# A change to a kernel

A Trainium2 kernel in raw Bass. Each change is traced through the code before it is run; then its result is given, and at the end why.

## The reference

~~~python
import numpy as np
import jax
import jax.numpy as jnp
def _softmax(x, axis=-1):
    return jax.nn.softmax(x, axis=axis)
def _gelu(x):
    return jax.nn.gelu(x, approximate=True)
def _silu(x):
    return jax.nn.silu(x)
def _sigmoid(x):
    return jax.nn.sigmoid(x)
def _layernorm(x, axis=-1, eps=1e-05):
    m = jnp.mean(x, axis=axis, keepdims=True)
    v = jnp.var(x, axis=axis, keepdims=True)
    return (x - m) / jnp.sqrt(v + eps)
def _scatter_add(tgt, idx, src, axis=0):
    return tgt.at[idx].add(src)
def _segment_sum(src, seg, n):
    return jax.ops.segment_sum(src, seg, n)
kernel_name = 'mk_rec_standalone_d1_rec_r8_6679c5'
def setup_inputs(seed: int=0):
    np.random.seed(seed)
    _w = jnp.asarray
    def _rec_inputs():
        import jax
        import jax.numpy as jnp
        _rk = jax.random.key(seed)
        r_x = 0.00021031 + 1.00007 * jax.random.normal(jax.random.fold_in(_rk, 1), (2048, 64, 128), jnp.float32)
        return r_x
    r_x = _rec_inputs()
    def _L0_rec_setup():
        import jax, jax.numpy as jnp
        import numpy as np
        NUM_FEATURES = 64
        _IU, _JU = np.triu_indices(NUM_FEATURES, k=1)
        key = jax.random.key(seed)
        x = jax.random.normal(key, (512, NUM_FEATURES, 128), dtype=jnp.float32)
        return {'x': x}
    _L0_rec_all = _L0_rec_setup()
    _L0_rec_in = {k: v for k, v in _L0_rec_all.items() if k in ()}
    del _L0_rec_all
    return {'r_x': r_x}
def reference(r_x):
    import jax
    import jax.numpy as jnp
    def _L0_rec_ref(x):
        import jax, jax.numpy as jnp
        import numpy as np
        NUM_FEATURES = 64
        _IU, _JU = np.triu_indices(NUM_FEATURES, k=1)
        gram = jnp.einsum('bfd,bgd->bfg', x, x)
        return gram[:, _IU, _JU]
    y = _L0_rec_ref(r_x)
    return y
_drawn_inputs = setup_inputs
def setup_inputs(seed=0):
    import zlib
    import numpy as np
    out = dict(_drawn_inputs(seed))
    spreads = {}
    factors = {}
    for name, (base, spread) in spreads.items():
        noise = np.random.default_rng([zlib.crc32(name.encode()), seed]).standard_normal(out[name].shape)
        drawn = base * np.exp(spread * noise) if base else spread * noise
        out[name] = jnp.asarray(drawn.astype(out[name].dtype))
    for name, factor in factors.items():
        out[name] = (out[name] * factor).astype(out[name].dtype)
    return out
~~~

## The kernel

This version passes the check below.

~~~python
def build(nc, x, out):
    import concourse.mybir as mybir
    from contextlib import ExitStack
    fp32 = mybir.dt.float32
    ALU = mybir.AluOpType
    P = 128
    BLK = 32
    B, F, D = x.shape
    NOUT = out.shape[1]
    HF = F // 2
    FPP = 8
    UB = P * FPP // F
    TH = FPP // 2
    UNITS = B // UB
    PAIRS = UB // 2
    GU = BLK // PAIRS
    GROUPS = UNITS // GU
    SG = 4
    SU = SG * GU
    STORES = GROUPS // SG
    XS, TS, XTS, QS = 8, 4, 8, 2
    BODY = QS * SU
    TURNS = UNITS // BODY
    BG = BODY // GU
    assert BODY % XS == BODY % XTS == 0 and UNITS == TURNS * BODY
    N0 = sum(F - 1 - i for i in range(HF))
    N1 = NOUT - N0
    UPPER = [(0, i, 2) for i in range(0, HF - 2, 2)] + [(0, HF - 2, 1), (0, HF - 1, 1)]
    LOWER = [(1, i, 2) for i in range(0, HF - 2, 2)] + [(1, HF - 2, 1)]
    BOTH = [piece for pair in zip(UPPER, LOWER) for piece in pair] + [UPPER[-1]]
    NP = len(BOTH)
    STORE_AT = 7
    x_units = x.rearrange("(u b) (g t) d -> u (b g) (t d)", b=UB, t=FPP)
    out_stores = out.rearrange("(s g b h) n -> s h b g n", g=SG, b=BLK, h=2)
    with ExitStack() as ctx:
        def sb(name, shape):
            return ctx.enter_context(nc.sbuf_tensor(name, shape, fp32))
        def sem(name):
            return ctx.enter_context(nc.semaphore(name))
        x_sb = sb("x_sb", [P, XS, FPP * D])
        xt_sb = sb("xt_sb", [P, XTS, UB * F])
        square = sb("square", [P, QS, SG, HF * F])
        upper = sb("upper", [P, QS, SG, N0])
        lower = sb("lower", [P, QS, SG, N1])
        ident = sb("ident", [P, P])
        xt_ps = ctx.enter_context(nc.psum_tensor("xt_ps", [P, TS, TH, P], fp32))
        gram_ps = ctx.enter_context(nc.psum_tensor("gram_ps", [P, BLK, F], fp32))
        ident_zeroed = sem("ident_zeroed")
        ident_ready = sem("ident_ready")
        loaded = [sem(f"loaded{s}") for s in range(XS)]
        transposed = sem("transposed")
        moved = sem("moved")
        grams = sem("grams")
        swapped = sem("swapped")
        packed = sem("packed")
        packed_early = sem("packed_early")
        packed_final = sem("packed_final")
        packed_final_low = sem("packed_final_low")
        stored = [sem(f"stored{s}") for s in range(QS)]
        block = ctx.enter_context(nc.Block())
        def known(turn):
            return isinstance(turn, int)
        def turns(eng, body):
            body(0)
            with eng.Fori(1, TURNS) as turn:
                body(turn)
        def store_half(eng, turn, s, g0, g1, half):
            p0, rows, cols = ((0, upper, slice(0, N0)), (HF, lower, slice(N0, NOUT)))[half]
            for h in range(2):
                q0 = h * F + p0
                eng.dma_start(out_stores[turn * QS + s, h, :, g0:g1, cols],
                              rows[q0:q0 + BLK, s, g0:g1, :]).then_inc(stored[s], 16)
        def pack(eng, copy, done, before, s, g0, g1, pieces, apart):
            for n, (half, i, count) in enumerate(pieces):
                rows, j0 = ((upper, 0), (lower, HF))[half]
                if before is not None:
                    eng.wait_ge(done, before + n - apart + 1)
                elif n >= apart:
                    eng.wait_ge(done, n - apart + 1)
                width = F - 1 - j0 - i
                at = sum(F - 1 - j0 - r for r in range(i))
                start = i * F + j0 + i + 1
                if count == 1:
                    src = square[:, s, g0:g1, start:start + width]
                    dst = rows[:, s, g0:g1, at:at + width]
                else:
                    src = square[:, s, g0:g1, start:start + 2 * (F + 1)].rearrange(
                        "p a (r j) -> p a r j", r=2)[:, :, :, 0:width]
                    dst = rows[:, s, g0:g1, at:at + 2 * width].rearrange("p a (r j) -> p a r j", r=2)
                copy(dst, src).then_inc(done, 1)
        @block.gpsimd
        def _(pool):
            nc.gpsimd.memset(ident[:, :], 0.0).then_inc(ident_zeroed, 1)
            pool.wait_ge(ident_zeroed, 1)
            nc.gpsimd.affine_select(out=ident[:, :], in_=ident[:, :], compare_op=ALU.not_equal, fill=1.0,
                                    base=0, pattern=[[-1, P]], channel_multiplier=1).then_inc(ident_ready, 1)
            def pack_store(turn, s):
                pool.wait_ge(swapped, (turn * QS + s + 1) * SG)
                if turn > 0:
                    pool.wait_ge(stored[s], turn * 64)
                before = None if turn == 0 and s == 0 else (turn * QS + s) * NP
                pack(pool, nc.gpsimd.tensor_copy, packed, before, s, 0, SG, BOTH, 2)
            for n in range(STORES - 1):
                pack_store(n // QS, n % QS)
        @block.sync
        def _(sp):
            def store(turn, s):
                sp.wait_ge(packed, (turn * QS + s + 1) * NP)
                for half in range(2):
                    store_half(sp, turn, s, 0, SG, half)
            def body(turn):
                for k in range(BODY):
                    if not (known(turn) and k < XS):
                        sp.wait_ge(transposed, 2 * (turn * BODY + k - XS + 1))
                    sp.dma_start(x_sb[:, k % XS, :], x_units[turn * BODY + k]).then_inc(loaded[k % XS], 16)
                    if k % SU == STORE_AT and not (known(turn) and turn == 0):
                        store(turn - 1, k // SU)
            turns(sp, body)
            t, s = TURNS - 1, QS - 1
            store(t, s - 1)
            sp.wait_ge(packed_early, NP)
            for half in range(2):
                store_half(sp, t, s, 0, SG - 1, half)
            sp.wait_ge(packed_final_low, len(LOWER))
            store_half(sp, t, s, SG - 1, SG, 1)
            sp.wait_ge(packed_final, len(UPPER))
            store_half(sp, t, s, SG - 1, SG, 0)
            for s in range(QS):
                sp.wait_ge(stored[s], 64 * (TURNS + (s == QS - 1)))
        @block.tensor
        def _(pe):
            def transpose_unit(turn, k):
                pe.wait_ge(loaded[k % XS], 16 * (turn * (BODY // XS) + k // XS + 1))
                for half in range(2):
                    k2 = 2 * k + half
                    if not (known(turn) and turn * 2 * BODY + k2 < TS):
                        pe.wait_ge(moved, turn * 2 * BODY + k2 - TS + 1)
                    for t in range(TH):
                        c = (half * TH + t) * D
                        last = nc.tensor.transpose(xt_ps[:, k2 % TS, t, :], x_sb[:, k % XS, c:c + D], ident[:, :])
                    last.then_inc(transposed, 1)
            def gram_unit(turn, k):
                pe.wait_ge(moved, 2 * (turn * BODY + k + 1))
                if k % GU == 0 and not (known(turn) and turn * BODY + k == 0):
                    pe.wait_ge(swapped, turn * BG + k // GU)
                for m in range(PAIRS):
                    for h in range(2):
                        xb = xt_sb[:, k % XTS, (2 * m + h) * F:(2 * m + h + 1) * F]
                        last = nc.tensor.matmul(gram_ps[h * F:(h + 1) * F, k % GU * PAIRS + m, :], xb, xb,
                                                start=True, stop=True)
                last.then_inc(grams, 1)
            def group(turn, g, final=False):
                if g + 1 < BG:
                    for u in range(GU):
                        transpose_unit(turn, (g + 1) * GU + u)
                elif not final:
                    for u in range(GU):
                        transpose_unit(turn + 1, u)
                for u in range(GU):
                    gram_unit(turn, g * GU + u)
            pe.wait_ge(ident_ready, 1)
            for u in range(GU):
                transpose_unit(0, u)
            for g in range(BG):
                group(0, g)
            with pe.Fori(1, TURNS - 1) as turn:
                for g in range(BG):
                    group(turn, g)
            for g in range(BG):
                group(TURNS - 1, g, final=True)
        @block.scalar
        def _(act):
            def move_half(turn, k, half):
                act.wait_ge(transposed, 2 * (turn * BODY + k) + half + 1)
                if half == 0 and not (known(turn) and turn * BODY + k < XTS):
                    act.wait_ge(grams, turn * BODY + k - XTS + 1)
                dst = xt_sb[:, k % XTS, :].rearrange("d (c t) -> d c t", t=FPP)[:, :, half * TH:(half + 1) * TH]
                nc.scalar.copy(dst, xt_ps[:, (2 * k + half) % TS, :, :].rearrange("d t c -> d c t")).then_inc(moved, 1)
            def body(turn):
                for k in range(BODY):
                    for half in range(2):
                        move_half(turn, k, half)
            turns(act, body)
            t, s = TURNS - 1, QS - 1
            act.wait_ge(swapped, GROUPS - 1)
            act.wait_ge(stored[s], t * 64)
            pack(act, nc.scalar.copy, packed_early, None, s, 0, SG - 1, BOTH, 2)
            act.wait_ge(swapped, GROUPS)
            pack(act, nc.scalar.copy, packed_final_low, None, s, SG - 1, SG, LOWER, 1)
        @block.vector
        def _(dve):
            def swap_group(turn, g):
                dve.wait_ge(grams, (turn * BG + g + 1) * GU)
                s, a = g // SG, g % SG
                if a == 0 and not (known(turn) and turn == 0):
                    dve.wait_ge(packed, (turn * QS + s - QS + 1) * NP)
                nc.vector.transpose(square[:, s, a, :].rearrange("p (i j) -> p j i", j=F),
                                    gram_ps.rearrange("p b j -> p j b")).then_inc(swapped, 1)
            def body(turn):
                for g in range(BG):
                    swap_group(turn, g)
            turns(dve, body)
            dve.wait_ge(swapped, GROUPS)
            dve.wait_ge(stored[QS - 1], (TURNS - 1) * 64)
            pack(dve, nc.vector.tensor_copy, packed_final, None, QS - 1, SG - 1, SG, UPPER, 1)
_IN = "r_x"
def kernel(**inputs):
    import numpy as np
    import concourse.bacc as bacc
    from concourse import mybir
    from concourse.bass_utils import run_bass_kernel_spmd
    a = np.ascontiguousarray(inputs[_IN])
    batches, features, _ = a.shape
    nc = bacc.Bacc("TRN2", target_bir_lowering=False, num_devices=1)
    x = nc.dram_tensor("x", a.shape, mybir.dt.float32, kind="ExternalInput").ap()
    out = nc.dram_tensor("out", (batches, features * (features - 1) // 2), mybir.dt.float32,
                         kind="ExternalOutput").ap()
    build(nc, x, out)
    r = run_bass_kernel_spmd(nc, [{"x": a}], core_ids=[0])
    return r.results[0]["out"]
~~~

## The check

Each version is built for the chip and then run in the instruction-level simulator with its race detector on. The run must end, and the outputs must be finite and agree with the reference within bounds. A version can fail by a data race, a semaphore race, a deadlock, NaN or inf, wrong values, a read of memory that it has not written, or a refusal by the build. The simulator fills memory that was never written with NaN and refuses most reads of bytes that still belong to an earlier tile.

## Change 1, to the kernel above

~~~diff
--- before.py
+++ after.py
@@ -11,6 +11,7 @@
     FPP = 8
     UB = P * FPP // F
     TH = FPP // 2
+    LU = 2
     UNITS = B // UB
     PAIRS = UB // 2
     GU = BLK // PAIRS
@@ -18,11 +19,11 @@
     SG = 4
     SU = SG * GU
     STORES = GROUPS // SG
-    XS, TS, XTS, QS = 8, 4, 8, 2
+    XS, TS, XTS, QS = 4, 4, 8, 2
     BODY = QS * SU
     TURNS = UNITS // BODY
     BG = BODY // GU
-    assert BODY % XS == BODY % XTS == 0 and UNITS == TURNS * BODY
+    assert BODY % (XS * LU) == BODY % XTS == 0 and UNITS == TURNS * BODY
     N0 = sum(F - 1 - i for i in range(HF))
     N1 = NOUT - N0
     UPPER = [(0, i, 2) for i in range(0, HF - 2, 2)] + [(0, HF - 2, 1), (0, HF - 1, 1)]
@@ -30,21 +31,21 @@
     BOTH = [piece for pair in zip(UPPER, LOWER) for piece in pair] + [UPPER[-1]]
     NP = len(BOTH)
     STORE_AT = 7
-    x_units = x.rearrange("(u b) (g t) d -> u (b g) (t d)", b=UB, t=FPP)
+    x_loads = x.rearrange("b f d -> (b f) d").rearrange("(n j p) d -> n p j d", p=P, j=LU * FPP)
     out_stores = out.rearrange("(s g b h) n -> s h b g n", g=SG, b=BLK, h=2)
     with ExitStack() as ctx:
         def sb(name, shape):
             return ctx.enter_context(nc.sbuf_tensor(name, shape, fp32))
         def sem(name):
             return ctx.enter_context(nc.semaphore(name))
-        x_sb = sb("x_sb", [P, XS, FPP * D])
+        x_sb = sb("x_sb", [P, XS, LU * FPP, D])
         xt_sb = sb("xt_sb", [P, XTS, UB * F])
         square = sb("square", [P, QS, SG, HF * F])
         upper = sb("upper", [P, QS, SG, N0])
         lower = sb("lower", [P, QS, SG, N1])
         ident = sb("ident", [P, P])
         xt_ps = ctx.enter_context(nc.psum_tensor("xt_ps", [P, TS, TH, P], fp32))
-        gram_ps = ctx.enter_context(nc.psum_tensor("gram_ps", [P, BLK, F], fp32))
+        gram_ps = ctx.enter_context(nc.psum_tensor("gram_ps", [P, GU, F, PAIRS], fp32))
         ident_zeroed = sem("ident_zeroed")
         ident_ready = sem("ident_ready")
         loaded = [sem(f"loaded{s}") for s in range(XS)]
@@ -110,12 +111,15 @@
                     store_half(sp, turn, s, 0, SG, half)
             def body(turn):
                 for k in range(BODY):
-                    if not (known(turn) and k < XS):
-                        sp.wait_ge(transposed, 2 * (turn * BODY + k - XS + 1))
-                    sp.dma_start(x_sb[:, k % XS, :], x_units[turn * BODY + k]).then_inc(loaded[k % XS], 16)
+                    n, slot = k // LU, k // LU % XS
+                    if k % LU == 0:
+                        if turn * BODY + k >= XS * LU:
+                            sp.wait_ge(transposed, 2 * (turn * BODY + k - (XS - 1) * LU))
+                        sp.dma_start(x_sb[:, slot, :, :], x_loads[turn * (BODY // LU) + n]).then_inc(loaded[slot], 16)
                     if k % SU == STORE_AT and not (known(turn) and turn == 0):
                         store(turn - 1, k // SU)
-            turns(sp, body)
+            for turn in range(TURNS):
+                body(turn)
             t, s = TURNS - 1, QS - 1
             store(t, s - 1)
             sp.wait_ge(packed_early, NP)
@@ -130,14 +134,15 @@
         @block.tensor
         def _(pe):
             def transpose_unit(turn, k):
-                pe.wait_ge(loaded[k % XS], 16 * (turn * (BODY // XS) + k // XS + 1))
+                n, slot = k // LU, k // LU % XS
+                pe.wait_ge(loaded[slot], 16 * (turn * (BODY // LU // XS) + n // XS + 1))
                 for half in range(2):
                     k2 = 2 * k + half
                     if not (known(turn) and turn * 2 * BODY + k2 < TS):
                         pe.wait_ge(moved, turn * 2 * BODY + k2 - TS + 1)
                     for t in range(TH):
-                        c = (half * TH + t) * D
-                        last = nc.tensor.transpose(xt_ps[:, k2 % TS, t, :], x_sb[:, k % XS, c:c + D], ident[:, :])
+                        j = k % LU * FPP + half * TH + t
+                        last = nc.tensor.transpose(xt_ps[:, k2 % TS, t, :], x_sb[:, slot, j, :], ident[:, :])
                     last.then_inc(transposed, 1)
             def gram_unit(turn, k):
                 pe.wait_ge(moved, 2 * (turn * BODY + k + 1))
@@ -146,7 +151,7 @@
                 for m in range(PAIRS):
                     for h in range(2):
                         xb = xt_sb[:, k % XTS, (2 * m + h) * F:(2 * m + h + 1) * F]
-                        last = nc.tensor.matmul(gram_ps[h * F:(h + 1) * F, k % GU * PAIRS + m, :], xb, xb,
+                        last = nc.tensor.matmul(gram_ps[h * F:(h + 1) * F, k % GU, :, m], xb, xb,
                                                 start=True, stop=True)
                 last.then_inc(grams, 1)
             def group(turn, g, final=False):
@@ -174,8 +179,8 @@
                 act.wait_ge(transposed, 2 * (turn * BODY + k) + half + 1)
                 if half == 0 and not (known(turn) and turn * BODY + k < XTS):
                     act.wait_ge(grams, turn * BODY + k - XTS + 1)
-                dst = xt_sb[:, k % XTS, :].rearrange("d (c t) -> d c t", t=FPP)[:, :, half * TH:(half + 1) * TH]
-                nc.scalar.copy(dst, xt_ps[:, (2 * k + half) % TS, :, :].rearrange("d t c -> d c t")).then_inc(moved, 1)
+                nc.scalar.copy(xt_sb[:, k % XTS, half * TH * P:(half + 1) * TH * P],
+                               xt_ps[:, (2 * k + half) % TS, :, :]).then_inc(moved, 1)
             def body(turn):
                 for k in range(BODY):
                     for half in range(2):
@@ -195,7 +200,7 @@
                 if a == 0 and not (known(turn) and turn == 0):
                     dve.wait_ge(packed, (turn * QS + s - QS + 1) * NP)
                 nc.vector.transpose(square[:, s, a, :].rearrange("p (i j) -> p j i", j=F),
-                                    gram_ps.rearrange("p b j -> p j b")).then_inc(swapped, 1)
+                                    gram_ps.rearrange("p u j m -> p j u m")).then_inc(swapped, 1)
             def body(turn):
                 for g in range(BG):
                     swap_group(turn, g)
~~~

### Trace

1. The diff, hunk by hunk.
- Constants: `LU = 2` is added, `XS` goes from 8 to 4, and the assert becomes `BODY % (XS * LU) == BODY % XTS == 0`.
- Input view: `x_units` becomes `x_loads`, shape n p j d.
- Tensors: `x_sb` becomes [128, 4, 16, 128], and `gram_ps` becomes [128, 4, 64, 8].
- SP: one load per two units, with a new wait on `transposed`. `turns(sp, body)` becomes a Python loop.
- PE: a new slot and count on `loaded`, and a new `x_sb` index. The gram output is now strided inside `gram_ps`.
- ACT: the copy writes contiguous columns of `xt_sb` instead of an interleave.
- DVE: the transpose reads `gram_ps` as `p j u m`.

2. Constants: UB = 128*8/64 = 16, UNITS = 128, PAIRS = 8, GU = 4, GROUPS = 32, SU = 16, STORES = 8, BODY = 32, TURNS = 4, BG = 8. The assert needs 32 % 8 = 0 and 128 = 4*32, and both hold. Semaphore `loaded` now has 4 entries, each indexed by a slot in 0..3.

3. Space. `x_sb` per partition was 8*1024*4 = 32768 bytes and is now 4*16*128*4 = 32768. `gram_ps` was 32*64*4 = 8192 and is now 4*64*8*4 = 8192. `xt_ps` stays 8192, so PSUM holds 16384 bytes, exactly eight banks. Nothing grows.

4. The load. Rows number 2048*64 = 131072, split as n = 64, j = 16, p = 128. So `x_sb[p, slot, j, :]` holds row 2048n + 128j + p. The source has steps 128, 16384 and 1 with counts 128, 16 and 128, and the destination is dense per partition with partitions from dim 0. Each run is 512 bytes. At most 2048 runs are spread over 16 engines, 128 each, far below 65,535. The last index is 3*16 + 15 = 63, in range.

5. Does each unit find its rows? Unit k of a turn has n = k//2, and `j = k % LU * FPP + half * TH + t`. For k = 5, half 1, t = 2: n = 2, slot 2, j = 8+4+2 = 14, row 4096 + 1792 + p = 5888 + p. Unit 5 starts at row 5120, and 5888 - 5120 = 768 = 6*128, which is column block half*4+t = 6. The transpose puts feature d on partitions and p on columns.

6. The ACT copy. It writes `half * TH * P:(half + 1) * TH * P`, columns 512..1023 for half 1, from `xt_ps[:, slot, :, :]` in order t, p. Column half*512 + t*128 + p is therefore the row inside the unit, batch*64 + feature. The old view had row p*8+t and wrote to that same column, so `xb` at `(2 * m + h) * F` still names batch 2m+h. Both operands hold 512 elements per partition and traverse in the same order, though the ranks differ: [128,512] against [128,4,128]. Would the builder insist on equal rank? The instruction takes a start and step/count pairs for each side, and nothing in the printed lines demands equal ranks; whether this builder checks is not shown, and the Trainium skill does not say. This remains a small doubt.

7. Slot reuse of `x_sb`. Units 0..7 load without a wait (k = 0, 2, 4, 6 into slots 0..3). At unit 8 the wait is 2*(8-6) = 4: units 0 and 1, both halves, are transposed, and those were slot 0's contents. At turn 2, k = 10: absolute unit 74, n = 5, slot 1, wait 2*68 = 136, which covers units 0..67; slot 1 previously held units 66 and 67. At the last load, unit 126, the wait is 240, units 0..119, and slot 3 held 118 and 119. `last.then_inc(transposed, 1)` sits on a PE matmul-class instruction, and the skill on TensorE states that these complete in program order, so the earlier three transposes are covered.

8. The `loaded` count. Load N = turn*16 + n is increment number N//4 + 1 of its slot. PE waits for `16 * (turn * (BODY // LU // XS) + n // XS + 1)` = 16*(4*turn + n//4 + 1). For turn 1, n = 0 that is 80, and N = 16 is indeed the fifth load of slot 0. In the last turn, n = 15 gives 256. Could two DMAs on one semaphore be in flight together, the hazard the DMA page warns about? The next load of the slot waits for transposes which themselves waited on the full count, so no. The two units of a load wait for the same value, and no increment can arrive between them.

9. Calls from PE with a register turn. `transpose_unit(turn + 1, u)` uses u in 0..3, so n and slot are Python ints and only the count holds the register. The last `final=True` group fetches nothing. Units 0..127 are each transposed once.

10. The SP loop unrolled. `known(turn)` is now always true; in the store guard `turn == 0` still excludes only turn 0. Stores fall at k = 7 and 23, outside the `k % LU == 0` branch, so they are still emitted. At turn 1, k = 7, store(0, 0) waits packed ≥ NP. Loads through unit 39 are issued by then; pack (0,0) needs groups 0..3, and PE has to transpose only through unit 19. At k = 23, store(0,1) needs groups 0..7, hence transposes through unit 35, and loads reach unit 55. No cycle. The tail's `store(t, s - 1)` = store(3,0) needs groups through 27 and all loads are issued. Each store still adds four times 16, so `stored` reaches 256 in slot 0, and 64*5 = 320 in slot 1 because the last store is split into a three-group part and a one-group part.

11. The gram output. `gram_ps[h*64:(h+1)*64, k % GU, :, m]` is 64 columns at a step of 8 floats, starting at byte 2048*u + 4m; its last byte lies at 4m + 63*32 + 3, at most 2047 within bank u. One bank per matmul holds. Each is `start=True, stop=True`, so clearing other columns' written bits leaves their data alone. The eight m values interleave without overlap and fill the bank; h splits partitions at 0 and 64. For these fp32 matmuls, each inside one bank, a strided PSUM output costs speed only.

12. The DVE read. `p u j m -> p j u m` has steps 8, 512, 1 and counts 64, 4, 8: three free dims. Per j it streams 32 elements with b = 8u + m, the same b as the old `k % GU * PAIRS + m`. Each 32x32 block thus turns 32 partitions i by 32 b, and `square` as `p j i` receives i in the same order. Output is 64*32 elements and input 64*4*8, equal. The ranks differ again, and the block's inner 32 spans two dims. In stream terms that is the same sequence; a builder check on equal shapes would be a refusal, and none is printed.

13. PSUM hazards. PE writes `gram_ps` for a new group only after `pe.wait_ge(swapped, turn * BG + k // GU)`, and DVE reads after grams ≥ 4 per group; bank u is still the unit's bank. ACT reads `xt_ps` slots, one bank each, and PE reuse waits for `moved` as before. For `xt_sb`, the half 0 wait on `grams` precedes both halves' writes.

14. Weighing. Slots, counts, order and layout all close. The riskiest new accesses are the `gram_ps` read across u and m, whose data order closes through `p j u m`, and `x_sb` reuse, closed by `2 * (turn * BODY + k - (XS - 1) * LU)`. What remains is a possible refusal of operands of unequal rank, in the ACT copy or the DVE transpose. The forecast is that the version passes.

Verdict before the run: it passes the check (chance of passing: 82 in 100).

### Result

The version passed the check. It also gave the right result on a Trainium2 chip.

## Why change 1 passed

A near version failed with a data race:

~~~text
RaceCondition: Single-core race (core 0)
WRITE(x_sb) without proper synchronization with prior op WRITE(x_sb) that updates loaded0 to 64, but this WRITE only waited on loaded0 >= 48. Both are SDMA packets (numbered per (queue, engine) ring, over the whole run, in the order their producers registered them): prior is packets on HWDGE queue of SP (qSPDynamicHW) engines 0,1,2,3,4,5,6,7,8,9,10,11,12,13,14,15 (#3 on engine 0); current is packets on HWDGE queue of SP (qSPDynamicHW) engines 0,1,2,3,4,5,6,7,8,9,10,11,12,13,14,15 (#4 on engine 0): same ring (engine 0), but no packet from #3 up to (not including) #4 carries DMB or WB, and a bit [cut]
[cut]
~~~

From that version to this one:

~~~diff
--- before.py
+++ after.py
@@ -114,5 +114,5 @@
                     n, slot = k // LU, k // LU % XS
                     if k % LU == 0:
-                        if not (known(turn) and n < XS):
+                        if turn * BODY + k >= XS * LU:
                             sp.wait_ge(transposed, 2 * (turn * BODY + k - (XS - 1) * LU))
                         sp.dma_start(x_sb[:, slot, :, :], x_loads[turn * (BODY // LU) + n]).then_inc(loaded[slot], 16)
~~~

The easiest place to break is reuse of an `x_sb` slot at a turn boundary. SP now runs `for turn in range(TURNS)`, so `known(turn)` is true in every turn there. The near version's `if not (known(turn) and n < XS)` therefore dropped the wait for n = 0..3 of every turn, not just the first.

Slot 0 takes loads 0, 4, 8 and 12 of turn 0, raising `loaded0` to 16, 32, 48 and 64. Turn 1's n = 0 is the fifth load of that slot. In the near version its newest inherited wait was `transposed` ≥ 48, from k = 30. That covers units 0..23, hence `loaded0` ≥ 48. This matches the message: the prior write updates `loaded0` to 64, while the current one waited only for 48.

The passing guard, `if turn * BODY + k >= XS * LU`, counts over the whole run. At turn 1, k = 0, it waits for 2*(32-6) = 52, so units 0..25 are transposed, including units 24 and 25 of load 12. PE waited for `loaded0` ≥ 64 before those transposes.

The rule comes from the code and the message. The DMA skill page agrees: two DMAs on the same ring are not ordered without a completion wait. The near version on a chip: not run.

The trace in hindsight. Step 7 decided it, with step 8 for the counts: the slot's previous units are transposed before its next load, and their transposes waited for the full `loaded` count. Step 7 tested unit 8, a middle load and the last, but neither quoted the absolute guard nor ran turn 1, k = 0, where the near version raced. Step 10 noted that `known(turn)` is always true on SP and applied it to the store guard alone. Steps 6 and 12 left open whether unequal operand ranks are refused; the passing build settles that for the ACT copy and the DVE transpose.

To carry over. When a loop with a register index is unrolled in Python, recheck every first-turn guard that tests `known(turn)` with an index inside the turn, and run by hand the first buffer reuses after a turn boundary.
